# A change to a kernel

A Trainium2 kernel in raw Bass. Each change is traced through the code before it is run; then its result is given, and at the end why.

## The inputs

From the reference program:

~~~python
kernel_name = 'mk_adaln_d1_jaxref_r8_5b7c06'
~~~

The reference program's inputs, by name, type and shape:

~~~text
L0_attn_u: float32 [32, 256, 128]
L0_attn_pre_norm_w: float32 [128]
L0_attn_in_proj_w: float32 [384, 128]
L0_attn_short_w: float32 [384, 1, 3]
L0_attn_short_b: float32 [384]
L0_attn_log_poles: float32 [128, 16, 1]
L0_attn_residues: float32 [128, 16]
L0_attn_D_skip: float32 [128]
L0_attn_out_proj_w: float32 [128, 128]
L0_attn_post_norm_w: float32 [128]
L0_attn_l1_w: float32 [336, 128]
L0_attn_l2_w: float32 [336, 128]
L0_attn_l3_w: float32 [128, 336]
L0_ffn_gate_w: float32 [2, 128]
L0_ffn_w1: float32 [2, 128, 512]
L0_ffn_b1: float32 [2, 512]
L0_ffn_w2: float32 [2, 512, 128]
L0_ffn_b2: float32 [2, 128]
L0_ffn_sw1: float32 [128, 512]
L0_ffn_sb1: float32 [512]
L0_ffn_sw2: float32 [512, 128]
L0_ffn_sb2: float32 [128]
L0_c: float32 [32, 128]
L0_wmod: float32 [128, 768]
~~~

## The kernel

This version passes the check below. Parts that the changes do not touch are left out, as marked.

~~~python
from contextlib import ExitStack
import concourse.bass as bass
from concourse import mybir
F32 = mybir.dt.float32
F32R = mybir.dt.float32r
BF16 = mybir.dt.bfloat16
ALU = mybir.AluOpType
ACT = mybir.ActivationFunctionType
ds = bass.ds
P = 128
LN_EPS = 1e-5
RMS_EPS = 1e-6
TILES = 4
GT = TILES * P
def pack_columns(widths):
    at, out = 0, {}
    for name, w in widths:
        out[name] = (at, at + w)
        at += w
    return out, at
def setup_columns(batch, poles, length):
    return pack_columns([("cT", batch), ("residues", poles), ("log_poles", poles), ("d_skip", 1),
# ... lines 23 to 38 stand in the diff
    PARTS = 3
    REG = PARTS * CG * NT
    HW = 3 * P
    SLOTS = 5
    EARLY = SLOTS - 1
    HALF = CG // 2
    LAST = NCG - 1
    assert length == 2 * P and ff % FFC == 0 and FW <= P and NCG % SLOTS == 1
    sc, setup_w = setup_columns(batch, poles, length)
    wc, weights_w = weight_columns(hidden)
# ... lines 49 to 54 stand in the diff
        def sem(name):
# ... lines 56 to 62 stand in the diff
        w_hi = sb("w_hi", [P, split_w], F32R)
        w_lo = sb("w_lo", [P, split_w], F32R)
        res = sb("res", [P, TOK])
# ... lines 66 to 70 left out
        mv = sb("mv", [P, TILES * 2])
        rstd = sb("rstd", [P, TILES])
        sumsq = sb("sumsq", [P, TILES])
# ... lines 74 to 79 stand in the diff
            toep_early = sb1("toep_early", EARLY * 2 * half_w, BF16)
            with ExitStack() as phase1_only:
                def sb0(name, width, dt=F32):
                    return phase1_only.enter_context(nc.sbuf_tensor(name, [P, width], dt))
                win_x1 = sb0("win_x1", P)
                win_taps = sb0("win_taps", 6 * P)
                silu_c = sb0("silu_c", batch)
                mod1 = sb0("mod1", SEQ * 2 * P)
# ... lines 88 to 100 stand in the diff
        def W(name):
            return w_sb[:, wc[name][0]:wc[name][1]]
        ident = C("ident")
# ... lines 104 to 111 left out
        mod_sb = y_all[0:batch, mod_at:mod_at + MOD * P]
        bias2 = y_all[0:batch, mod_at + MOD * P:mod_at + (MOD + 3) * P]
        sign = y_all[0:batch, mod_at + (MOD + 3) * P:mod_at + (MOD + 5) * P]
        taps_row = y_all[:, mod_at + (MOD + 5) * P:mod_at + (MOD + 11) * P]
# ... lines 116 to 129 stand in the diff
        def toeplitz_half(i):
            t, at = (toep_early, i) if i < 2 * EARLY else (toep_late, i - 2 * EARLY)
            return t[:, at * half_w:(at + 1) * half_w]
        block = ctx.enter_context(nc.Block())
        x_tok = x.rearrange("(t p) c -> p t c", p=P)
        xin3 = xin[:, :].rearrange("p (t c) -> p t c", c=P)
        out_tok = out.rearrange("(t p) c -> p t c", p=P)
        res3 = res[:, :].rearrange("p (t c) -> p t c", c=P)
        def hold(engine, name, value):
            engine.wait_ge(S[name], value)
            engine.sem_inc(passed[str(engine.engine)], 1)
        def tok(s, j):
            return res[:, ds(s * GT + j * P, P)]
        def group(s):
            return res[:, ds(s * GT, GT)]
# ... lines 145 to 154 left out
        def mod_rows(first, count, s):
            v = mod_dram.ap()[ds(s * SEQ, SEQ), first * P:(first + count) * P]
            return bass.AP(tensor=v.tensor, offset=v.offset, ap=[[0, P]] + [list(d) for d in v.ap])
        def mod_tile(t, row, rows, b):
            at = (b * rows + row) * P
            return t[:, at:at + P]
        def per_sequence(t, row, rows):
            v = t[:, :].rearrange("p (b r c) -> p b r c", b=SEQ, r=rows)[:, :, row:row + 1, :]
            return v.to_broadcast([P, SEQ, TILES // SEQ, P])
        def tiles(ap):
            return ap.rearrange("p (b q c) -> p b q c", b=SEQ, c=P)
        def phase1(engine, step, setup_part=None):
# ... lines 167 to 175 left out
        def z_bank(n, odd_step, lag):
            return bank[(1, 5)[(odd_step + lag) % 2] + n]
        def has(s, g_lag, loop):
# ... lines 179 to 187 stand in the diff
            engine.wait_ge(S["y_act"], NCG // SLOTS * Y_ACT + 2)
# ... lines 189 to 200 stand in the diff
                src = bass.AP(tensor=rows.tensor, offset=first * P, ap=[[0, partitions], [1, count * P]])
                sp.dma_start(dst, src).then_inc(S["rows_in"], 16)
            sp.dma_start(cst[:, :], setup[:, 0:setup_w - length]).then_inc(S["setup_in"], 16)
            sp.dma_start(wmod_sb, wmod).then_inc(S["wmod_in"], 16)
            sp.dma_start(time, setup[:, setup_w - length:]).then_inc(S["time_in"], 16)
            row_copies(bias2, 0, 3, batch)
            row_copies(taps_row, 3, 6, P)
            sp.dma_start(win_sb, win).then_inc(S["win_in"], 16)
# ... lines 209 to 215 stand in the diff
                tiles_of = slice(first * TILES, end * TILES)
                sp.dma_start(res3[:, tiles_of, :], x_tok[:, tiles_of, :]).then_inc(S[done], 16)
            def load_mod1(s):
                sp.wait_ge(S["h_s"], s)
                sp.dma_start(mod1[:, :], mod_rows(0, 2, s)).then_inc(S["mod1_in"], 16)
# ... lines 221 to 224 left out
            sp.dma_start(w_sb[:, :], weights).then_inc(S["w_in"], 16)
            sp.dma_start(l3_sb[:, :], l3w).then_inc(S["w_in"], 16)
            sp.wait_ge(S["filt_ready"], 1)
# ... lines 228 to 230 left out
            def load_toeplitz(cg, slot, half):
                src = filt_dram.ap()[ds(cg * CG + half * HALF, HALF), 0:1]
                rows = bass.AP(tensor=src.tensor, offset=src.offset, ap=[[1, P], [HW, HALF * PARTS], [1, 2 * P]])
                dst = toeplitz_half(2 * slot + half).rearrange("p (r k) -> p r k", k=2 * P)
# ... lines 235 to 241 left out
            sp.wait_ge(S["zx2_s"], NG)
            sp.wait_ge(S["xvT_s"], NG)
            for h in range(2):
                load_toeplitz(EARLY, EARLY, h)
            def refill(r, slot):
                for h in range(2):
                    sp.wait_ge(S["conv_mm"], ((r - 1) * SLOTS + slot) * 2 + h + 1)
                    load_toeplitz(r * SLOTS + slot, slot, h)
            with sp.Fori(1, NCG // SLOTS) as r:
                for slot in range(SLOTS):
# ... lines 252 to 277 stand in the diff
            act.wait_ge(S["setup_in"], 16)
            act.activation(silu_c[:, :], C("cT"), ACT.Silu).then_inc(S["silu"], 1)
            act.wait_ge(S["time_in"], 16)
            for n in range(poles):
                lp = C("log_poles")[:, n:n + 1]
                act.activation(decay[n], time, ACT.Exp, scale=lp).then_inc(S["decay_done"], 1)
            act.wait_ge(S["raw_in"], 16)
# ... lines 285 to 288 left out
            act.activation(w_hi[:, raw_w:], ident, ACT.Identity, scale=0.0, bias=gate_diff[:, :]).then_inc(S["w_hi_s"], 1)
            def step(s, odd, loop=False):
# ... lines 291 to 305 left out
                if has(s, 3, loop):
                    for n, (k, dst, scale) in enumerate(((1, acc1, C("short_w")[:, 5:6]), (2, accv, 1.0))):
# ... lines 308 to 310 left out
                        act.activation(dst[:, :], z_bank(n, odd, 3)[:, :], ACT.Identity, scale=scale,
                                       bias=C("short_b")[:, k:k + 1]).then_inc(S["acc_s"], 1)
                if has(s, 3, loop):
                    hold(act, "zx2_s", s - 2)
                    act.activation(x2T[:, ds((s - 3) * GT, GT)], bank[3][:, :], ACT.Identity,
                                   bias=C("short_b")[:, 0:1]).then_inc(S["x2_s"], 1)
# ... lines 317 to 319 left out
            def setup_part(s):
                if s == P1_LAG - 1:
                    act.wait_ge(S["mod_out"], 16)
                    act.wait_ge(S["filt_out"], 16)
# ... lines 324 to 326 left out
            def put(cg, b):
                hold(act, "conv_mm", 2 * (cg + 1))
                act.activation(y_all[:, ds(cg * (REG // 2), CG * NT)], CB[b][:, :], ACT.Copy).then_inc(S["y_act"], 1)
            act.sem_inc(S["y_act"], 1)
            with act.Fori(0, NCG // SLOTS) as r:
# ... lines 332 to 372 stand in the diff
            dve.wait_ge(S["setup_in"], 16)
            dve.tensor_tensor(gate_diff[:, :], C("gate")[:, 1:2], C("gate")[:, 0:1], ALU.subtract).then_inc(S["gate_set"], 1)
            dve.wait_ge(S["mod_mm"], 1)
            m = bank[5][0:batch, :]
            m2 = bank[6][0:batch, 0:2 * P]
            def row(n, count=1):
                return mod_sb[:, n * P:(n + count) * P]
            dve.wait_ge(S["rows_in"], 32)
# ... lines 381 to 388 left out
            dve.tensor_tensor(bias2[:, 0:P], bias2[:, 0:P], bias2[:, P:2 * P], ALU.add).then_inc(S["mod_a"], 1)
# ... lines 390 to 400 left out
            dve.tensor_tensor(row(5), row(6), bias2[:, 0:P], ALU.mult).then_inc(S["mod_ready"], 1)
# ... lines 402 to 410 left out
            dve.wait_ge(S["filt_acc"], poles)
            dve.tensor_tensor(filt, filt, filt_r, ALU.add).then_inc(S["filt_sum"], 1)
            dve.wait_ge(S["filt_sum"], 1)
            dve.tensor_tensor(filt[:, 0:1], filt[:, 0:1], C("d_skip"), ALU.add).then_inc(S["filt_d"], 1)
            def scale_win():
                dve.wait_ge(S["win_in"], 16)
                dve.wait_ge(S["rows_in"], 32)
                dve.tensor_scalar(win_x1[:, :], win_sb[:, P:2 * P], C("pre_w"), None, ALU.mult)
                for k in range(3):
                    for n, at_w in enumerate((0, 2 * P)):
                        at = (3 * n + k) * P
# ... lines 422 to 427 stand in the diff
                dve.wait_ge(S["filt_d"], 1)
                dve.tensor_copy(taps[0], filt).then_inc(S["filt_1"], 1)
                dve.wait_ge(S["filt_1"], 1)
                dve.tensor_tensor(filt_r, filt, taps[0], ALU.subtract).then_inc(S["filt_2"], 1)
# ... lines 432 to 434 left out
                dve.tensor_tensor(taps[2], filt_r, taps[1], ALU.subtract).then_inc(S["filt_ready"], 1)
            high = w_hi[:, :].bitcast(F32)
            def split_weights():
                dve.wait_ge(S["w_hi_s"], 1)
# ... lines 439 to 450 stand in the diff
                    i = dve.scalar_tensor_tensor(dst(j), cent(j), rstd[:, j:j + 1],
                                                 mod_tile(rows, shift_row[0], shift_row[1], j * P // length),
                                                 ALU.mult, ALU.add)
                return i
# ... lines 455 to 463 left out
            def step(s, odd, loop=False):
# ... lines 465 to 487 left out
            dve.sem_inc(S["rest_s"], 1)
# ... lines 489 to 492 left out
            def put(cg, b):
                dve.wait_ge(S["conv_mm"], 2 * (cg + 1))
                dve.tensor_copy(y_all[:, ds(cg * (REG // 2), CG * NT)], CB[b][:, :]).then_inc(S["y_dve"], 1)
            dve.sem_inc(S["y_dve"], 1)
            with dve.Fori(0, NCG // SLOTS) as r:
                for b in range(1, SLOTS, 2):
# ... lines 499 to 555 stand in the diff
            pool.memset(filt_p, 0.0).then_inc(S["filt_zero"], 1)
            pool.memset(half[:, :], -0.5).then_inc(S["half_set"], 1)
            pool.wait_ge(S["half_set"], 1)
            pool.wait_ge(S["mod_out"], 16)
            def inverse_root(dst, src, mul, eps, mid, done, n):
                pool.tensor_scalar(dst, src, mul, eps, ALU.mult, ALU.add).then_inc(S[mid], 1)
                pool.wait_ge(S[mid], n)
                pool.tensor_tensor(dst, dst, half[:, :], ALU.pow).then_inc(S[done], 1)
            var = mv[:, :].rearrange("p (j k) -> p j k", k=2)[:, :, 1]
            def step(s, odd, loop=False):
                if has(s, 0, loop):
                    hold(pool, "mvar1", s + 1)
                    if has(s, 1, loop):
                        hold(pool, "h_s", s)
                    inverse_root(rstd[:, :], var, 1.0, LN_EPS, "veps1", "rstd1_s", s + 1)
                if has(s, 1, loop):
                    hold(pool, "sumsq1_s", s)
                    if has(s, 2, loop):
                        hold(pool, "hnorm_s", s - 1)
                    inverse_root(rms[:, :], sumsq[:, :], 1.0 / P, RMS_EPS, "meps1", "rms1_s", s)
                if has(s, 3, loop):
                    pool.wait_ge(S["conv_s"], s - 2)
                    pool.wait_ge(S["acc_s"], (s - 2) * 2)
                    if has(s, 4, loop):
                        pool.wait_ge(S["trx"], s - 3)
                    a, v, dst = (t[:, :].rearrange("p (j t) -> p j t", t=P) for t in (acc1, accv, xvT))
                    pool.tensor_tensor(dst[:, :, ::-1], a, v, ALU.mult).then_inc(S["xvT_s"], 1)
                if has(s, 4, loop):
                    pool.wait_ge(S["rest_s"], s - 2)
                    pool.tensor_copy(xv_part(1, s - 4), packed(rest[:, :])).then_inc(S["xv2_s"], 1)
# ... lines 586 to 609 stand in the diff
                        if isinstance(s, int) and s == 0:
# ... lines 611 to 636 stand in the diff
                return i
            def by_sequence(ap):
                return ap.rearrange("p (b t) -> p b t", t=length)
# ... lines 640 to 646 left out
            def step(s, odd, loop=False):
                if has(s, 2, loop):
                    pe.wait_ge(S["hnorm_s"], s - 1)
                    if has(s, 3, loop):
                        pe.wait_ge(S["hT_s"], s - 2)
                    transposes(bank[0], hnorm).then_inc(S["trh"], 1)
                if has(s, 4, loop):
                    pe.wait_ge(S["xvT_s"], s - 3)
                    pe.wait_ge(S["rest_s"], s - 3)
                    transposes(bank[4], xvT).then_inc(S["trx"], 1)
                if has(s, 3, loop):
                    if has(s, 4, loop):
                        pe.wait_ge(S["x2_s"], s - 3)
                    with_taps(bank[3], hT[1 - odd], 0).then_inc(S["zx2_s"], 1)
                if has(s, 2, loop):
                    pe.wait_ge(S["hT_s"], s - 1)
                    if has(s, 4, loop):
                        pe.wait_ge(S["conv_s"], s - 3)
                    pe.matmul(z_bank(0, odd, 2)[:, :], win_x1[:, :], hT[odd][:, :], start=True, stop=True).then_inc(S["z_s"], 1)
                    if has(s, 4, loop):
                        pe.wait_ge(S["acc_s"], (s - 3) * 2)
                    with_taps(z_bank(1, odd, 2), hT[odd], 3).then_inc(S["z_s"], 1)
# ... lines 669 to 671 left out
            def convolve(r, slot):
# ... lines 673 to 676 left out
                dst = CB[slot][:, :].rearrange("p (c b h) -> p c b h", c=CG, h=2)
                for c in range(CG):
                    if c % HALF == 0:
                        pe.wait_ge(toep_in[2 * slot + c // HALF], (r + 1) * 16)
                    T = toeplitz_half(2 * slot + c // HALF)
                    first = True
                    for part_t in range(PARTS):
                        for part_x in range(PARTS - part_t):
                            at_x = (r * SLOTS + slot) * REG + part_x * CG * NT + c * NT
                            last = part_t == PARTS - 1
                            rows = xv[:, ds(at_x, NT)].rearrange("p (b h) -> p b h", h=2)
# ... lines 688 to 692 left out
                            first = False
                    if c % HALF == HALF - 1:
                        i.then_inc(S["conv_mm"], 1)
            with pe.Fori(0, NCG // SLOTS) as r:
                for slot in range(SLOTS):
                    convolve(r, slot)
# ... lines 699 to 785 stand in the diff
    from concourse.bass_utils import run_bass_kernel_spmd
    a = {k.removeprefix("L0_"): np.asarray(v) for k, v in inputs.items()}
    u = a["attn_u"]
    batch, length, d = u.shape
    poles, ff, hidden = a["attn_residues"].shape[1], a["attn_l1_w"].shape[0], a["ffn_sw1"].shape[1]
    f = np.float32
    def chunks(w, rows):
        return w.reshape(-1, rows, w.shape[-1]).transpose(1, 0, 2).reshape(rows, -1)
    setup = np.concatenate([
# ... lines 795 to 797 left out
        np.broadcast_to(np.arange(length, dtype=f), (d, length))], axis=1)
    downs = [a["ffn_sw2"], a["ffn_w2"][1], a["ffn_w2"][0]]
# ... lines 800 to 807 stand in the diff
                                a["attn_short_w"][2 * d:, 0, :].T.reshape(-1)]),
    }
    arrays = {k: np.ascontiguousarray(v) for k, v in arrays.items()}
# ... lines 811 to 817 stand in the diff
~~~

## The check

Each version is built for the chip and then run in the instruction-level simulator with its race detector on. The run must end, and the outputs must be finite and agree with the reference within bounds. A version can fail by a data race, a semaphore race, a deadlock, NaN or inf, wrong values, a read of memory that it has not written, or a refusal by the build. The simulator fills memory that was never written with NaN and refuses most reads of bytes that still belong to an earlier tile.

## Change 1, to the kernel above

~~~diff
--- before.py
+++ after.py
@@ -23,16 +23,17 @@
                          ("short_w", 9), ("short_b", 3), ("pre_w", 1), ("post_w", 1), ("gate", 2),
                          ("ident", P), ("time", length)])
 def weight_columns(hidden):
-    return pack_columns([("out", P), ("down", 3 * hidden), ("up_b", 3 * hidden // P)])
+    return pack_columns([("out", P), ("up_b", 3 * hidden // P)])
 def split_columns(ff, hidden):
     return pack_columns([("l1", ff), ("l2", ff), ("up", 3 * hidden), ("gate", P)])
-def adaln_block(nc, x, setup, wmod, win, weights, raw, l3w, rows, out, batch, length, poles, ff, hidden):
+def adaln_block(nc, x, setup, wmod, win, weights, downs, raw, l3w, rows, out, batch, length, poles, ff, hidden):
     TOK = batch * length
     NG = TOK // GT
     NT = TOK // P
     SEQ = GT // length
     FFC = 3
     FW = ff // FFC
+    HC = hidden // P
     UP = 3 * hidden // P
     CG = 8
     NCG = P // CG
@@ -49,6 +50,7 @@
     fc, split_w = split_columns(ff, hidden)
     raw_w = split_w - P
     MOD = 7
+    RING = 4
     with ExitStack() as ctx:
         def sb(name, shape, dt=F32):
             return ctx.enter_context(nc.sbuf_tensor(name, shape, dt))
@@ -56,7 +58,7 @@
             return ctx.enter_context(nc.semaphore(name))
         bank = [ctx.enter_context(nc.psum_tensor(f"bank{i}", [P, 512], F32)) for i in range(8)]
         filt_dram = nc.dram_tensor("filter_parts", [P, PARTS * HW], BF16)
-        mod_dram = nc.dram_tensor("modulation", [batch, MOD * P], F32)
+        mod_dram = nc.dram_tensor("modulation", [batch, 5 * P], F32)
         cst = sb("cst", [P, setup_w - length])
         w_sb = sb("w_sb", [P, weights_w])
         l3_sb = sb("l3_sb", [FW, FFC * P])
@@ -74,6 +76,7 @@
         rms = sb("rms", [P, TILES])
         half = sb("half", [P, TILES])
         gate_diff = sb("gate_diff", [P, 1])
+        gT = sb("gT", [P, 2 * batch])
         with ExitStack() as early:
             def sb1(name, width, dt=F32):
                 return early.enter_context(nc.sbuf_tensor(name, [P, width], dt))
@@ -88,13 +91,16 @@
                 hT = [sb0(f"hT{i}", GT) for i in range(2)]
                 hnorm, acc1, accv, xvT, rest = (sb0(n, GT) for n in ("hnorm", "acc1", "accv", "xvT", "rest"))
             toep_late = sb1("toep_late", 2 * half_w, BF16)
-        hid = sb("hid", [P, UP * GT])
+        hid_hi, hid_lo = (sb(f"hid_{h}", [P, RING * GT], F32R) for h in ("hi", "lo"))
+        hid = sb("hid", [P, RING * GT])
+        down_raw = hid[:, 0:UP * P]
+        w_down = [sb(f"w_down_{h}", [P, UP * P], F32R) for h in ("hi", "lo")]
         mlp = sb("mlp", [FW, FFC * GT])
-        yx, y2, yc, xin, ffo, cent2 = (sb(n, [P, GT]) for n in ("yx", "y2", "yc", "xin", "ffo", "cent2"))
+        yx, y2, yc, xin, ffoT, cent2 = (sb(n, [P, GT]) for n in ("yx", "y2", "yc", "xin", "ffoT", "cent2"))
         znorm = hn2 = yx
         zT, h2T, h2T1, h2T0 = ([sb(f"{n}_{h}", [P, GT], F32R) for h in ("hi", "lo")] for n in ("zT", "h2T", "h2T1", "h2T0"))
-        mod3 = sb("mod3", [P, SEQ * 4 * P])
-        modg = sb("modg", [P, SEQ * P])
+        mod3 = sb("mod3", [P, SEQ * 3 * P])
+        g_now = sb("g_now", [P, 2 * SEQ])
         junk2 = sb("junk2", [P, GT], BF16)
         def C(name):
             return cst[:, sc[name][0]:sc[name][1]]
@@ -116,14 +122,15 @@
         win_sb = y_all[:, mod_at + (MOD + 11) * P:mod_at + (MOD + 14) * P]
         raw_sb = x2T[:, TOK - raw_w:TOK]
         wmod_sb = x2T[:, TOK - raw_w - 6 * P:TOK - raw_w]
-        names = """setup_in time_in wmod_in win_in raw_in w_in x_in0 x_in1 x_in2 rows_in mod_out filt_out silu mod_mm mod_a mod_b mod_c mod_ready
+        names = """down_in setup_in time_in wmod_in win_in raw_in w_in x_in0 x_in1 x_in2 rows_in mod_out filt_out silu mod_mm mod_a mod_b mod_c mod_ready
         half_set decay_done filt_acc filt_zero filt_sum filt_d filt_1 filt_2 filt_3 filt_ready win_scaled w_hi_s w_lo_s gate_set
         mod1_in bn1 mvar1 veps1 rstd1_s cent_s h_s sumsq1_s meps1 rms1_s hnorm_s trh hT_s z_s zx2_s acc_s x2_s tap1 conv_s
         xvT_s trx xv1_s rest_s xv2_s rest_free
         conv_mm y_act y_dve
         yc_s trY yx_s up_mm up_act up_dve outp y2_s sumsq2 meps2 rms2 znorm_s trZ zT_hi zT_lo l3_mm xu_g xu_s ag_s xn_s
-        bn2 mvar2 veps2 rstd2_s cent2_s h2_s trH h2T_hi h2T_lo router x1_s x0_s down_mm down_free addb fin
-        xin_in mod3_in modg_in stored""".split()
+        gT_mm gT_s wd_hi wd_lo lo_dve lo_pool down_s ffoT_s trO g_now_s
+        bn2 mvar2 veps2 rstd2_s cent2_s h2_s trH h2T_hi h2T_lo router x1_s x0_s fin
+        xin_in mod3_in stored""".split()
         S = {n: sem(n) for n in names}
         toep_in = [sem(f"toep_in{i}") for i in range(2 * SLOTS)]
         passed = {str(e.engine): sem(f"passed{i}") for i, e in enumerate((nc.scalar, nc.vector, nc.gpsimd))}
@@ -179,9 +186,10 @@
             return loop or 0 <= s - g_lag < NG
         def phase3(engine, step):
             step(0, True, False)
-            with engine.Fori(1, NG) as s:
-                step(s, True, True)
-            step(NG, False, True)
+            step(1, True, True)
+            with engine.Fori(2, NG) as s:
+                step(s, True, True, done=True)
+            step(NG, False, True, done=True)
         CB = bank[3:8]
         Y_ACT, Y_DVE = (SLOTS + 1) // 2, SLOTS // 2
         def all_y(engine):
@@ -189,12 +197,48 @@
             engine.wait_ge(S["y_dve"], NCG // SLOTS * Y_DVE + 1)
         def copy_y(engine, s):
             engine.tensor_copy(by_channel(yc[:, :]), y_group(s)).then_inc(S["yc_s"], 1)
-        KS = UP + 2 * FFC
+        BEFORE = 7
+        MLP = 2 * FFC
+        KS = UP + MLP
         UB = bank[4:8]
-        def up_filled(s, k):
-            return s * KS - UP + k + 1
-        def up_emptied(s, k):
-            return s * (KS // 2) - UP // 2 + k // 2 + 1
+        DVE_FULL = (1, 2, 3)
+        LO_POOL = (8,)
+        def ffn_place(k):
+            return k if k < BEFORE else k + MLP
+        FFN_PLACES = [ffn_place(k) for k in range(UP)]
+        MLP_PLACES = [BEFORE + j for j in range(MLP)]
+        ALL = sorted(FFN_PLACES + MLP_PLACES)
+        BY_ACT = set(FFN_PLACES + MLP_PLACES[0::2])
+        BY_DVE = set([ffn_place(k) for k in DVE_FULL] + MLP_PLACES[1::2])
+        def places(s):
+            if isinstance(s, int) and s == 0:
+                return MLP_PLACES
+            return FFN_PLACES if isinstance(s, int) and s == NG else ALL
+        def count(kind, s, q):
+            here = sum(1 for i in places(s) if i in kind and i <= q)
+            if isinstance(s, int) and s == 0:
+                return here
+            return sum(1 for i in MLP_PLACES if i in kind) + (s - 1) * len(kind) + here
+        def filled(s, q):
+            return count(set(ALL), s, q)
+        def same_bank_before(s, q):
+            here = [i for i in places(s) if i < q and i % 4 == q % 4]
+            if here:
+                return s, here[-1]
+            if isinstance(s, int) and s == 0:
+                return None
+            return s - 1, [i for i in places(s - 1) if i % 4 == q % 4][-1]
+        def slot_used(s, k):
+            return (s - 1) * UP + k - RING + 1
+        LO_DVE = [k for k in range(UP) if k not in LO_POOL]
+        def ring(t, k):
+            return t[:, (k % RING) * GT:(k % RING + 1) * GT]
+        def low_of_hidden(engine, s, k):
+            engine.wait_ge(S["up_act"], count(BY_ACT, s, ffn_place(k)))
+            if k in DVE_FULL:
+                engine.wait_ge(S["up_dve"], count(BY_DVE, s, ffn_place(k)))
+            engine.tensor_tensor(ring(hid_lo, k), ring(hid, k), ring(hid_hi, k).bitcast(F32),
+                                 ALU.subtract).then_inc(S["lo_pool" if k in LO_POOL else "lo_dve"], 1)
         @block.sync
         def _(sp):
             def row_copies(dst, first, count, partitions):
@@ -209,7 +253,7 @@
             sp.dma_start(res3[:, 0:P1_LAG * TILES, :], x_tok[:, 0:P1_LAG * TILES, :]).then_inc(S["x_in0"], 16)
             sp.dma_start(raw_sb, raw).then_inc(S["raw_in"], 16)
             sp.wait_ge(S["mod_ready"], 1)
-            sp.dma_start(mod_dram.ap(), mod_sb).then_inc(S["mod_out"], 16)
+            sp.dma_start(mod_dram.ap(), mod_sb[:, 0:5 * P]).then_inc(S["mod_out"], 16)
             sp.wait_ge(S["mod_out"], 16)
             sp.dma_start(mod1[:, :], mod_rows(0, 2, 0)).then_inc(S["mod1_in"], 16)
             def load_x(first, end, done):
@@ -252,26 +296,24 @@
                     refill(r, slot)
             refill(NCG // SLOTS, 0)
             sp.wait_ge(S["conv_mm"], 2 * LAST)
+            sp.dma_start(down_raw, downs).then_inc(S["down_in"], 16)
             sp.dma_start(xin3, x_tok[:, 0:TILES, :]).then_inc(S["xin_in"], 16)
-            sp.dma_start(mod3[:, :], mod_rows(2, 4, 0)).then_inc(S["mod3_in"], 16)
-            def step(s, mixer, ffn, last=False):
-                if mixer and not last:
-                    sp.wait_ge(S["xn_s"], s + 1)
-                    sp.dma_start(xin3, x_tok[:, ds((s + 1) * TILES, TILES), :]).then_inc(S["xin_in"], 16)
-                    sp.wait_ge(S["addb"], s + 1)
-                    sp.dma_start(mod3[:, :], mod_rows(2, 4, s + 1)).then_inc(S["mod3_in"], 16)
-                if ffn:
-                    sp.wait_ge(S["fin"], s)
-                    sp.dma_start(out_tok[:, ds((s - 1) * TILES, TILES), :], res3[:, ds((s - 1) * TILES, TILES), :]).then_inc(S["stored"], 16)
-                if mixer:
-                    if ffn:
-                        sp.wait_ge(S["down_free"], s + 1)
-                    sp.dma_start(modg[:, :], mod_rows(6, 1, s)).then_inc(S["modg_in"], 16)
-            step(0, True, False)
-            with sp.Fori(1, NG - 1) as s:
-                step(s, True, True)
-            step(NG - 1, True, True, last=True)
-            step(NG, False, True)
+            sp.dma_start(mod3[:, :], mod_rows(2, 3, 0)).then_inc(S["mod3_in"], 16)
+            def load(s):
+                sp.wait_ge(S["xn_s"], s + 1)
+                sp.dma_start(xin3, x_tok[:, ds((s + 1) * TILES, TILES), :]).then_inc(S["xin_in"], 16)
+                sp.wait_ge(S["h2_s"], s + 1)
+                sp.dma_start(mod3[:, :], mod_rows(2, 3, s + 1)).then_inc(S["mod3_in"], 16)
+            def store(g):
+                sp.wait_ge(S["fin"], g + 1)
+                sp.dma_start(out_tok[:, ds(g * TILES, TILES), :], res3[:, ds(g * TILES, TILES), :]).then_inc(S["stored"], 16)
+            load(0)
+            load(1)
+            with sp.Fori(2, NG - 1) as s:
+                store(s - 2)
+                load(s)
+            for g in range(NG - 3, NG):
+                store(g)
             sp.wait_ge(S["stored"], 16 * NG)
         @block.scalar
         def _(act):
@@ -332,41 +374,61 @@
                 for b in range(0, SLOTS, 2):
                     put(r * SLOTS + b, b)
             put(LAST, 0)
+            act.wait_ge(S["w_in"], 32)
+            act.wait_ge(S["down_in"], 16)
+            act.activation(w_down[0][:, :], down_raw, ACT.Copy).then_inc(S["wd_hi"], 1)
             def relu(s, k):
-                act.wait_ge(S["up_mm"], up_filled(s, k))
-                act.activation(hid[:, k * GT:(k + 1) * GT], UB[k % 4][:, :], ACT.Relu,
-                               bias=W("up_b")[:, k:k + 1]).then_inc(S["up_act"], 1)
-            def step3(s, mixer, ffn):
+                q = ffn_place(k)
+                act.wait_ge(S["up_mm"], filled(s, q))
+                if not (isinstance(s, int) and slot_used(s, k) <= 0):
+                    act.wait_ge(S["down_s"], slot_used(s, k))
+                outs = (hid_hi,) if k in DVE_FULL else (hid, hid_hi)
+                for t in outs:
+                    i = act.activation(ring(t, k), UB[q % 4][:, :], ACT.Relu, bias=W("up_b")[:, k:k + 1])
+                i.then_inc(S["up_act"], 1)
+            def step3(s, mixer, ffn, done=False):
                 if ffn:
                     relu(s, 0)
-                    relu(s, 2)
                 if mixer:
                     act.wait_ge(S["y2_s"], s + 1)
                     for j in range(TILES):
                         i = act.activation(junk2[:, j * P:(j + 1) * P], y2[:, j * P:(j + 1) * P], ACT.Square, accum_out=sumsq[:, j:j + 1])
                     i.then_inc(S["sumsq2"], 1)
                 if ffn:
-                    relu(s, 4)
-                    relu(s, 6)
+                    for k in (1, 2, 3):
+                        relu(s, k)
                 if mixer:
                     act.wait_ge(S["rms2"], s + 1)
                     for j in range(TILES):
                         i = act.activation(znorm[:, j * P:(j + 1) * P], y2[:, j * P:(j + 1) * P], ACT.Copy, scale=rms[:, j:j + 1])
                     i.then_inc(S["znorm_s"], 1)
                 if ffn:
-                    relu(s, 8)
+                    relu(s, 4)
                 if mixer:
                     act.wait_ge(S["trZ"], s + 1)
                     act.activation(zT[0][:, :], bank[1][:, :], ACT.Copy).then_inc(S["zT_hi"], 1)
                 if ffn:
-                    relu(s, 10)
+                    for k in range(5, BEFORE):
+                        relu(s, k)
                 if mixer:
                     for n in range(FFC):
-                        k = UP + 2 * n
-                        act.wait_ge(S["up_mm"], up_filled(s, k))
-                        act.activation(mlp[:, n * GT:(n + 1) * GT], UB[k % 4][0:FW, :], ACT.Gelu_apprx_tanh).then_inc(S["up_act"], 1)
+                        q = MLP_PLACES[2 * n]
+                        act.wait_ge(S["up_mm"], filled(s, q))
+                        act.activation(mlp[:, n * GT:(n + 1) * GT], UB[q % 4][0:FW, :], ACT.Gelu_apprx_tanh).then_inc(S["up_act"], 1)
+                if ffn:
+                    for k in range(BEFORE, UP):
+                        relu(s, k)
+                if mixer:
                     act.wait_ge(S["trH"], s + 1)
                     act.activation(h2T[0][:, :], bank[1][:, :], ACT.Copy).then_inc(S["h2T_hi"], 1)
+                if ffn:
+                    act.wait_ge(S["down_s"], s * UP)
+                    act.wait_ge(S["g_now_s"], s)
+                    for b in range(SEQ):
+                        of_b = slice(b * length, (b + 1) * length)
+                        i = act.activation(ffoT[:, of_b], bank[3][:, of_b], ACT.Identity, scale=g_now[:, 2 * b + 1:2 * b + 2],
+                                           bias=g_now[:, 2 * b:2 * b + 1])
+                    i.then_inc(S["ffoT_s"], 1)
             phase3(act, step3)
         @block.vector
         def _(dve):
@@ -422,6 +484,10 @@
                         i = dve.scalar_tensor_tensor(win_taps[:, at:at + P], win_sb[:, at_w:at_w + P], C("pre_w"), taps_row[:, at:at + P],
                                                      ALU.mult, ALU.mult)
                 i.then_inc(S["win_scaled"], 1)
+                dve.wait_ge(S["gT_mm"], 1)
+                for k in range(2):
+                    i = dve.tensor_copy(gT[:, :].rearrange("p (b k) -> p k b", k=2)[:, k, :], bank[4][:, k * batch:(k + 1) * batch])
+                i.then_inc(S["gT_s"], 1)
             def split_filter():
                 taps = [filt_p[:, n * HW + P - 1:n * HW + P - 1 + length] for n in range(PARTS)]
                 dve.wait_ge(S["filt_zero"], 1)
@@ -439,12 +505,14 @@
                 dve.scalar_tensor_tensor(w_lo[:, 0:2 * ff], raw_sb[:, 0:2 * ff], C("post_w"), high[:, 0:2 * ff], ALU.mult, ALU.subtract)
                 dve.scalar_tensor_tensor(w_lo[:, raw_w:], high[:, raw_w:], -1.0, gate_diff[:, :].to_broadcast([P, P]), ALU.mult, ALU.add)
                 dve.tensor_tensor(w_lo[:, 2 * ff:raw_w], raw_sb[:, 2 * ff:], high[:, 2 * ff:raw_w], ALU.subtract).then_inc(S["w_lo_s"], 1)
-            def normalise(s, dst, cent, rows, scale_row, shift_row, tag, rstd_tag):
+            def normalise(s, dst, cent, rows, scale_row, shift_row, tag, rstd_tag, meanwhile=None):
                 for j in range(TILES):
                     i = dve.scalar_tensor_tensor(cent(j), tok(s, j), mv[:, 2 * j:2 * j + 1],
                                                  mod_tile(rows, scale_row[0], scale_row[1], j * P // length),
                                                  ALU.subtract, ALU.mult)
                 i.then_inc(S[tag], 1)
+                if meanwhile:
+                    meanwhile()
                 dve.wait_ge(S[tag], s + 1)
                 dve.wait_ge(S[rstd_tag], s + 1)
                 for j in range(TILES):
@@ -499,57 +567,74 @@
                     put(r * SLOTS + b, b)
             all_y(dve)
             copy_y(dve, 0)
+            dve.wait_ge(S["wd_hi"], 1)
+            dve.tensor_tensor(w_down[1][:, :], down_raw, w_down[0][:, :].bitcast(F32), ALU.subtract).then_inc(S["wd_lo"], 1)
             def relu(s, k):
-                dve.wait_ge(S["up_mm"], up_filled(s, k))
-                dve.tensor_scalar(hid[:, k * GT:(k + 1) * GT], UB[k % 4][:, :], W("up_b")[:, k:k + 1], 0.0,
-                                  ALU.add, ALU.max).then_inc(S["up_dve"], 1)
+                q = ffn_place(k)
+                dve.wait_ge(S["up_mm"], filled(s, q))
+                if not (isinstance(s, int) and slot_used(s, k) <= 0):
+                    dve.wait_ge(S["down_s"], slot_used(s, k))
+                dve.tensor_scalar(ring(hid, k), UB[q % 4][:, :], W("up_b")[:, k:k + 1], 0.0, ALU.add, ALU.max).then_inc(S["up_dve"], 1)
             def low_part(parts, src, done):
                 dve.tensor_tensor(parts[1][:, :], src, parts[0][:, :].bitcast(F32), ALU.subtract).then_inc(S[done], 1)
-            def step3(s, mixer, ffn):
+            def finish(g):
+                dve.wait_ge(S["trO"], g + 1)
+                dve.tensor_tensor(group(g), group(g), bank[3][:, :], ALU.add).then_inc(S["fin"], 1)
+            def step3(s, mixer, ffn, done=False):
                 if mixer:
                     dve.wait_ge(S["trY"], s + 1)
                     dve.tensor_tensor(yx[:, :], bank[0][:, :], x2T[:, ds(s * GT, GT)], ALU.mult).then_inc(S["yx_s"], 1)
                 if ffn:
                     dve.wait_ge(S["router"], s)
                     for h in range(2):
-                        i = dve.scalar_tensor_tensor(h2T1[h][:, :], bank[2][:, :], 0.0, h2T[h][:, :].bitcast(F32), ALU.is_gt, ALU.mult)
+                        i = dve.scalar_tensor_tensor(h2T1[h][:, :], bank[1][:, :], 0.0, h2T[h][:, :].bitcast(F32), ALU.is_gt, ALU.mult)
                     i.then_inc(S["x1_s"], 1)
-                    relu(s, 1)
                 if mixer:
                     dve.wait_ge(S["outp"], s + 1)
                     dve.tensor_tensor(y2[:, :], bank[2][:, :], group(s), ALU.add).then_inc(S["y2_s"], 1)
-                if ffn:
-                    for k in (3, 5, 7, 9):
+                if done:
+                    finish(s - 2)
+                if ffn:
+                    low_of_hidden(dve, s, 0)
+                    for k in DVE_FULL:
                         relu(s, k)
+                        low_of_hidden(dve, s, k)
+                    for k in (4, 5):
+                        low_of_hidden(dve, s, k)
                 if mixer:
                     dve.wait_ge(S["zT_hi"], s + 1)
                     low_part(zT, bank[1][:, :], "zT_lo")
                 if ffn:
-                    relu(s, 11)
+                    low_of_hidden(dve, s, 6)
                 if mixer:
                     for n in range(FFC):
-                        k = UP + 2 * n + 1
-                        dve.wait_ge(S["up_mm"], up_filled(s, k))
-                        dve.wait_ge(S["up_act"], up_emptied(s, k - 1))
+                        q = MLP_PLACES[2 * n + 1]
+                        dve.wait_ge(S["up_mm"], filled(s, q))
+                        dve.wait_ge(S["up_act"], count(BY_ACT, s, q))
                         m = mlp[:, n * GT:(n + 1) * GT]
-                        dve.tensor_tensor(m, UB[k % 4][0:FW, :], m, ALU.mult).then_inc(S["up_dve"], 1)
+                        dve.tensor_tensor(m, UB[q % 4][0:FW, :], m, ALU.mult).then_inc(S["up_dve"], 1)
+                if ffn:
+                    low_of_hidden(dve, s, 7)
+                if mixer:
                     dve.wait_ge(S["l3_mm"], s + 1)
                     dve.wait_ge(S["xu_s"], s + 1)
-                    dve.tensor_tensor(tiles(y2[:, :]), tiles(bank[2][:, :]), per_sequence(mod3, 0, 4), ALU.mult).then_inc(S["ag_s"], 1)
+                    dve.tensor_tensor(tiles(y2[:, :]), tiles(bank[2][:, :]), per_sequence(mod3, 0, 3), ALU.mult).then_inc(S["ag_s"], 1)
                     dve.wait_ge(S["ag_s"], s + 1)
                     dve.tensor_tensor(group(s), y2[:, :], xin[:, :], ALU.add).then_inc(S["xn_s"], 1)
                     hold(dve, "xn_s", s + 1)
                     statistics(s, "bn2", "mvar2")
-                    normalise(s, lambda j: hn2[:, j * P:(j + 1) * P], lambda j: cent2[:, j * P:(j + 1) * P], mod3, (1, 4), (2, 4), "cent2_s", "rstd2_s").then_inc(S["h2_s"], 1)
+                    normalise(s, lambda j: hn2[:, j * P:(j + 1) * P], lambda j: cent2[:, j * P:(j + 1) * P], mod3, (1, 3), (2, 3),
+                              "cent2_s", "rstd2_s", (lambda: low_of_hidden(dve, s, 9)) if ffn else None).then_inc(S["h2_s"], 1)
+                elif ffn:
+                    low_of_hidden(dve, s, 9)
+                if ffn:
+                    for k in (10, 11):
+                        low_of_hidden(dve, s, k)
                 if mixer:
                     dve.wait_ge(S["h2T_hi"], s + 1)
                     low_part(h2T, bank[1][:, :], "h2T_lo")
-                if ffn:
-                    dve.wait_ge(S["down_mm"], s)
-                    dve.wait_ge(S["modg_in"], s * 16)
-                    dve.tensor_tensor(tiles(ffo[:, :]), tiles(bank[3][:, :]), per_sequence(modg, 0, 1), ALU.mult).then_inc(S["down_free"], 1)
-            dve.sem_inc(S["down_free"], 1)
             phase3(dve, step3)
+            finish(NG - 1)
         @block.gpsimd
         def _(pool):
             pool.sem_inc(S["rest_free"], 1)
@@ -586,24 +671,21 @@
                     pool.wait_ge(S["xv2_s"], s - 3)
                     pool.tensor_tensor(xv_part(2, s - 4), packed(rest[:, :]), xv_part(1, s - 4), ALU.subtract).then_inc(S["rest_free"], 1)
             phase1(pool, step)
-            def finish(g):
-                pool.wait_ge(S["down_free"], g + 2)
-                pool.wait_ge(S["addb"], g + 1)
-                pool.tensor_tensor(group(g), group(g), ffo[:, :], ALU.add).then_inc(S["fin"], 1)
             def step3(s, mixer, ffn, done=False, last=False):
                 if ffn:
                     pool.wait_ge(S["x1_s"], s)
                     for h in range(2):
                         i = pool.tensor_tensor(h2T0[h][:, :], h2T[h][:, :].bitcast(F32), h2T1[h][:, :].bitcast(F32), ALU.subtract)
                     i.then_inc(S["x0_s"], 1)
-                if done:
-                    finish(s - 2)
+                    if done:
+                        pool.wait_ge(S["ffoT_s"], s - 1)
+                    pool.tensor_copy(g_now[:, :], gT[:, ds((s - 1) * 2 * SEQ, 2 * SEQ)]).then_inc(S["g_now_s"], 1)
                 if mixer:
                     hold(pool, "sumsq2", s + 1)
                     inverse_root(rms[:, :], sumsq[:, :], 1.0 / P, RMS_EPS, "meps2", "rms2", s + 1)
                     pool.wait_ge(S["mod3_in"], (s + 1) * 16)
                     pool.wait_ge(S["xin_in"], (s + 1) * 16)
-                    pool.tensor_tensor(tiles(cent2[:, :]), tiles(y2[:, :]), per_sequence(mod3, 0, 4), ALU.mult).then_inc(S["xu_g"], 1)
+                    pool.tensor_tensor(tiles(cent2[:, :]), tiles(y2[:, :]), per_sequence(mod3, 0, 3), ALU.mult).then_inc(S["xu_g"], 1)
                     pool.wait_ge(S["xu_g"], s + 1)
                     pool.tensor_tensor(xin[:, :], xin[:, :], cent2[:, :], ALU.add).then_inc(S["xu_s"], 1)
                     if not last:
@@ -611,26 +693,30 @@
                             all_y(pool)
                         pool.wait_ge(S["trY"], s + 1)
                         copy_y(pool, s + 1)
+                if ffn:
+                    for k in LO_POOL:
+                        low_of_hidden(pool, s, k)
+                if mixer:
                     hold(pool, "mvar2", s + 1)
                     inverse_root(rstd[:, :], var, 1.0, LN_EPS, "veps2", "rstd2_s", s + 1)
-                    pool.wait_ge(S["h2_s"], s + 1)
-                    for j in range(TILES):
-                        i = pool.tensor_tensor(tok(s, j), tok(s, j), mod_tile(mod3, 3, 4, j * P // length), ALU.add)
-                    i.then_inc(S["addb"], 1)
             step3(0, True, False)
             step3(1, True, True)
             with pool.Fori(2, NG - 1) as s:
                 step3(s, True, True, done=True)
             step3(NG - 1, True, True, done=True, last=True)
             step3(NG, False, True, done=True)
-            finish(NG - 1)
         @block.tensor
         def _(pe):
             pe.wait_ge(S["silu"], 1)
             pe.wait_ge(S["wmod_in"], 16)
             pe.matmul(bank[5][0:batch, :], silu_c[:, :], wmod_sb[:, 0:512], start=True, stop=True)
             pe.matmul(bank[6][0:batch, 0:256], silu_c[:, :], wmod_sb[:, 512:768], start=True, stop=True).then_inc(S["mod_mm"], 1)
+            pe.wait_ge(S["mod_ready"], 1)
+            for k, row in enumerate((5, 6)):
+                i = pe.transpose(bank[4][:, k * batch:(k + 1) * batch], mod_sb[:, row * P:(row + 1) * P], ident[0:batch, 0:batch])
+            i.then_inc(S["gT_mm"], 1)
             pe.wait_ge(S["win_scaled"], 1)
+            pe.wait_ge(S["gT_s"], 1)
             def transposes(dst, src):
                 for j in range(TILES):
                     i = pe.transpose(dst[:, j * P:(j + 1) * P], src[:, j * P:(j + 1) * P], ident)
@@ -699,87 +785,101 @@
             convolve(NCG // SLOTS, 0)
             pe.wait_ge(S["w_lo_s"], 1)
             pe.wait_ge(S["w_in"], 32)
-            def up_free(s, k):
-                before = (s, k - 4) if k >= 4 else (s - 1, KS - 2 + k if k < 2 else KS - 6 + k)
-                if isinstance(s, int) and s == 0 and k - 4 < UP:
+            pe.wait_ge(S["wd_lo"], 1)
+            def bank_free(s, q):
+                before = same_bank_before(s, q)
+                if before is None:
                     return
-                pe.wait_ge(S["up_act" if k % 2 == 0 else "up_dve"], up_emptied(*before))
+                if before[1] in BY_ACT:
+                    pe.wait_ge(S["up_act"], count(BY_ACT, *before))
+                if before[1] in BY_DVE:
+                    pe.wait_ge(S["up_dve"], count(BY_DVE, *before))
             def split_matmul(dst, column, width, src):
                 for w, x, first, last in ((w_hi, src[0], True, False), (w_hi, src[1], False, False), (w_lo, src[0], False, True)):
                     i = pe.matmul(dst, w[:, column:column + width], x[:, :], start=first, stop=last)
                 return i
-            def up(s, k, src):
-                up_free(s, k)
-                split_matmul(UB[k % 4][:, :], fc["up"][0] + k * P, P, src).then_inc(S["up_mm"], 1)
-            def down(tile, chunks, done=False):
-                for n in chunks:
-                    i = pe.matmul(bank[3][:, tile * P:(tile + 1) * P], hid[:, n * GT + tile * P:n * GT + (tile + 1) * P],
-                                  W("down")[:, n * P:(n + 1) * P], start=n == 0, stop=n == UP - 1)
-                if done:
-                    i.then_inc(S["down_mm"], 1)
-            def step3(s, mixer, ffn):
+            def up(s, first, end=None):
+                for k in range(first, end or first + 1):
+                    q = ffn_place(k)
+                    bank_free(s, q)
+                    split_matmul(UB[q % 4][:, :], fc["up"][0] + k * P, P, (h2T, h2T1, h2T0)[k // HC]).then_inc(S["up_mm"], 1)
+            def down(s, k):
+                if k in LO_POOL:
+                    pe.wait_ge(S["lo_pool"], (s - 1) * len(LO_POOL) + LO_POOL.index(k) + 1)
+                else:
+                    pe.wait_ge(S["lo_dve"], (s - 1) * len(LO_DVE) + LO_DVE.index(k) + 1)
+                hi, lo = (w[:, k * P:(k + 1) * P] for w in w_down)
+                for w, x, n in ((hi, hid_hi, 0), (hi, hid_lo, 1), (lo, hid_hi, 2)):
+                    i = pe.matmul(bank[3][:, :], w, ring(x, k), start=k == 0 and n == 0, stop=k == UP - 1 and n == 2)
+                i.then_inc(S["down_s"], 1)
+            def transpose_output(g):
+                pe.wait_ge(S["ffoT_s"], g + 1)
+                transposes(bank[3], ffoT).then_inc(S["trO"], 1)
+            def step3(s, mixer, ffn, done=False):
                 if mixer:
                     pe.wait_ge(S["yc_s"], s + 1)
                     transposes(bank[0], yc).then_inc(S["trY"], 1)
                 if ffn:
                     pe.wait_ge(S["h2T_hi"], s)
                     pe.wait_ge(S["h2T_lo"], s)
-                    split_matmul(bank[2][:, :], fc["gate"][0], P, h2T).then_inc(S["router"], 1)
-                    for k in range(0, 3):
-                        up(s, k, h2T)
-                    pe.wait_ge(S["x1_s"], s)
+                    split_matmul(bank[1][:, :], fc["gate"][0], P, h2T).then_inc(S["router"], 1)
+                    up(s, 0)
                 if mixer:
                     pe.wait_ge(S["yx_s"], s + 1)
                     for j in range(TILES):
                         i = pe.matmul(bank[2][:, j * P:(j + 1) * P], yx[:, j * P:(j + 1) * P], W("out"), start=True, stop=True)
                     i.then_inc(S["outp"], 1)
-                if ffn:
-                    up(s, 3, h2T)
-                    for k in range(4, 8):
-                        up(s, k, h2T1)
-                    pe.wait_ge(S["x0_s"], s)
-                    for k in range(8, 10):
-                        up(s, k, h2T0)
-                if ffn:
-                    for k in range(10, 12):
-                        up(s, k, h2T0)
+                if done:
+                    transpose_output(s - 2)
+                if ffn:
+                    up(s, 1, 4)
+                    if done:
+                        pe.wait_ge(S["fin"], s - 1)
+                    down(s, 0)
+                    pe.wait_ge(S["x1_s"], s)
+                    up(s, 4)
+                    down(s, 1)
+                    up(s, 5)
+                    down(s, 2)
                 if mixer:
                     pe.wait_ge(S["znorm_s"], s + 1)
                     transposes(bank[1], znorm).then_inc(S["trZ"], 1)
                 if ffn:
-                    pe.wait_ge(S["down_free"], s)
-                    pe.wait_ge(S["up_act"], up_emptied(s, 6))
-                    pe.wait_ge(S["up_dve"], up_emptied(s, 7))
-                    down(0, range(0, 7))
+                    down(s, 3)
+                    up(s, 6)
                 if mixer:
                     pe.wait_ge(S["zT_hi"], s + 1)
                     pe.wait_ge(S["zT_lo"], s + 1)
-                    for k in range(UP, KS):
-                        n, name = (k - UP) // 2, ("l1", "l2")[(k - UP) % 2]
-                        up_free(s, k)
-                        split_matmul(UB[k % 4][0:FW, :], fc[name][0] + n * FW, FW, zT).then_inc(S["up_mm"], 1)
-                if ffn:
-                    pe.wait_ge(S["up_act"], up_emptied(s, UP - 2))
-                    pe.wait_ge(S["up_dve"], up_emptied(s, UP - 1))
-                    down(0, range(7, UP))
-                    down(1, range(0, 2))
-                if mixer:
-                    pe.wait_ge(S["up_dve"], up_emptied(s, KS - 1))
+                    for j, q in enumerate(MLP_PLACES):
+                        n, name = j // 2, ("l1", "l2")[j % 2]
+                        bank_free(s, q)
+                        split_matmul(UB[q % 4][0:FW, :], fc[name][0] + n * FW, FW, zT).then_inc(S["up_mm"], 1)
+                if ffn:
+                    up(s, 7)
+                    down(s, 4)
+                if mixer:
+                    pe.wait_ge(S["up_dve"], count(BY_DVE, s, MLP_PLACES[-1]))
                     for j in range(TILES):
                         for n in range(FFC):
                             i = pe.matmul(bank[2][:, j * P:(j + 1) * P], mlp[:, n * GT + j * P:n * GT + (j + 1) * P],
                                           l3_sb[:, n * P:(n + 1) * P], start=n == 0, stop=n == FFC - 1)
                     i.then_inc(S["l3_mm"], 1)
                 if ffn:
-                    down(1, range(2, UP))
-                    down(2, range(UP))
-                    down(3, range(0, 6))
+                    pe.wait_ge(S["x0_s"], s)
+                    up(s, 8)
+                    for k in (5, 6, 7):
+                        down(s, k)
+                        up(s, k + 4)
+                    down(s, 8)
+                    down(s, 9)
                 if mixer:
                     pe.wait_ge(S["h2_s"], s + 1)
                     transposes(bank[1], hn2).then_inc(S["trH"], 1)
                 if ffn:
-                    down(3, range(6, UP), done=True)
+                    down(s, 10)
+                    down(s, 11)
             phase3(pe, step3)
+            transpose_output(NG - 1)
 def kernel(**inputs):
     import numpy as np
     import concourse.bacc as bacc
@@ -800,8 +900,9 @@
     up_b = [a["ffn_sb1"], a["ffn_b1"][1], a["ffn_b1"][0]]
     arrays = {
         "x": u.reshape(batch * length, d), "setup": setup, "wmod": a["wmod"], "win": a["attn_in_proj_w"].T,
-        "weights": np.concatenate([a["attn_out_proj_w"].T] + [chunks(w, P) for w in downs]
+        "weights": np.concatenate([a["attn_out_proj_w"].T]
                                   + [b.reshape(-1, P).T for b in up_b], axis=1),
+        "downs": np.concatenate([chunks(w, P) for w in downs], axis=1),
         "raw": np.concatenate([a["attn_l1_w"].T, a["attn_l2_w"].T, a["ffn_sw1"], a["ffn_w1"][1], a["ffn_w1"][0]], axis=1),
         "l3w": chunks(a["attn_l3_w"].T, ff // 3),
         "rows": np.concatenate([a["ffn_b2"].reshape(-1), a["ffn_sb2"], a["attn_short_w"][:d, 0, :].T.reshape(-1),
@@ -811,7 +912,7 @@
     nc = bacc.Bacc("TRN2", target_bir_lowering=False, num_devices=1)
     aps = {k: nc.dram_tensor(k, v.shape, mybir.dt.from_np(v.dtype), kind="ExternalInput").ap() for k, v in arrays.items()}
     out = nc.dram_tensor("out", (batch * length, d), F32, kind="ExternalOutput").ap()
-    adaln_block(nc, *(aps[k] for k in ("x", "setup", "wmod", "win", "weights", "raw", "l3w", "rows")), out,
+    adaln_block(nc, *(aps[k] for k in ("x", "setup", "wmod", "win", "weights", "downs", "raw", "l3w", "rows")), out,
                 batch, length, poles, ff, hidden)
     r = run_bass_kernel_spmd(nc, [arrays], core_ids=[0])
     return r.results[0]["out"].reshape(batch, length, d)
~~~

### Trace

1. The diff in order.
 - `weight_columns` loses `down`; `downs` becomes an input; `HC`, `RING = 4` appear; `mod_dram` keeps 5 rows; `gT` is added.
 - `hid` becomes three rings of 4 slots; `down_raw` is a view of `hid`; `w_down` hi/lo and `g_now` are added; `ffo` becomes `ffoT`; `mod3` has 3 rows and `modg` goes.
 - Semaphores are renamed, and `phase3` peels step 1.
 - Place arithmetic (`BEFORE`, `MLP_PLACES`, `count`, `same_bank_before`, `slot_used`) replaces `up_filled`/`up_emptied`.
 - SP loads and stores, ACT and DVE relus, and the DVE `finish` change.
 - Pool loses `addb`/`finish` and gains `g_now` and chunk 8. PE gets a split down projection into bank 3 and an output transpose.

2. Shapes. `CB[b][:, :]` is 512 wide and is copied to `CG * NT` columns, so NT = 64, TOK = 8192, batch = 32, NG = 16, SEQ = 2. Twelve chunks give hidden = 512, UP = 12, HC = 4. FFN places are 0..6 and 13..17; MLP places are 7..12. BY_ACT has 15 members, BY_DVE has 6.

3. Space, in bytes per partition. The late region is three rings 24576, `w_down` 12288, `mlp` 6144, six work tiles 12288, eight split tiles 16384, `mod3` 3072, `junk2` 1024, `g_now` 16: 75792. Persistent tiles: `res` and `x2T` 65536, `y_all` 49152 (16 regions of 1536 bf16), `w_hi`/`w_lo` 19456 if ff = 384, `l3_sb` 1536, `w_sb` 560, `cst` 4*(177+2*poles), `gT` 256, small printed ones about 100. With 16 poles the total is near 213.2 kB against about 212,800. With ff = 342 it is near 212.5 kB. The Trainium skill's SBUF page gives only about 208 KiB usable. Lines 66 to 70 are not printed, so this stays open; growth of the persistent and late tiles together over the old version is about 4.3 KB.

4. Staging of `down_raw`. Does the DMA after `conv_mm` >= 30 hit a live Toeplitz slot? Each half is 6 KiB. If the late tiles start where `toep_early` did, `hid` begins at 16 KiB, and the last group reads slot 0 at 0..12 KiB. Slot 1, at 12..24 KiB, ended with the 30th increment. ACT writes `w_down[0]` after `put(LAST, 0)` has waited for 32, and after `down_in`. DVE subtracts after `wd_hi`. The first `relu(1, 0)` overwrites `hid` only after `up_mm`, issued by PE behind `pe.wait_ge(S["wd_lo"], 1)`. Closed.

5. `gT`. PE transposes rows 5 and 6 after `mod_ready` into bank 4, DVE copies after `gT_mm`, and PE waits for `gT_s` before phase 1 reuses bank 4. Pairs (b, k) put the bias at 2b and the scale at 2b+1, matching `g_now`. Pool rewrites `g_now` at s >= 2 after `ffoT_s` >= s-1. Closed.

6. Counts. For s = 1, `filled(1, 0)` = 6+0+1 = 7, PE's seventh fill. For s = 2, place 13: 6+18+14 = 38, the right ordinal. At s = 16 only FFN places remain: `filled(16, 13)` = 6+270+8 = 284, the right ordinal. `bank_free(1, 0)` gives (0, 12), `up_dve` >= 3, the three step-0 products. Place 17 in bank 5 looks back to 13; at s = NG place 15 looks back to 3 and waits for both readers.

7. Ring. `slot_used(2, 0)` = 12-4+1 = 9, the down of chunk 8 of step 1, the last user of slot 0. `slot_used(1, 4)` = 1. `LO_DVE` has 11 entries, and DVE issues 0..7, 9, 10, 11 in that order; Pool issues 8. Each down waits for its low part, and so for the readers of `hid`.

8. Can step s lock? PE: router, up0, outp, trO, up1..3, `fin`, down0, up4, down1, up5, down2, then `znorm_s`. ACT reaches znorm after relu 1..3, which need nothing later. DVE's low 5 waits for ACT's relu 5 behind trZ; PE issues trZ after down2, needing only low 2. `up(s, 6)` precedes zT. relu 11 needs down7, whose low 7 follows the products. Low 8 on Pool precedes `mvar2`; low 9 sits before DVE's `rstd2_s` wait; down9 precedes trH. down10 needs low 10 after `h2_s`, which waits for nothing on PE. No cycle; the last step is the same without the mixer waits.

9. Removed waits. Pool lost `h2_s` before rewriting `cent2`, but `x1_s` >= s in the next step comes from DVE after that normalisation. `mod3` is reloaded after `h2_s`, which follows Pool's `xu_s`. `fin` on DVE precedes the store, and 1 + 1 + 13 loads cover groups 1..15 while stores cover 0..15. Bank 1 carries router, trZ and trH, separated by `x1_s`, `zT_lo` and `h2T_lo`. Bank 3 passes down, ACT, trO, DVE, with `fin` before down0.

10. Values. `w_down` chunk as weights and ring as moving operand give channels by tokens; three passes sum into one group with start only at k = 0, n = 0. ACT scales per channel and per sequence, PE transposes back, DVE adds. Input order `HC` = 4 matches `downs`. Values hold.

11. Do two engines touch one PSUM bank at once? For chunks 1, 2, 3, ACT's `relu` reads `UB[q % 4]` into `hid_hi`, and DVE's `relu` reads the same bank into `hid`. Both wait on `up_mm` `filled(s, q)` and on `down_s`; neither waits for the other. The Trainium skill's PSUM page counts concurrent ScalarE and VectorE reads of one bank and quadrant as a collision. The earlier pairs on one bank were ordered: `low_part` waits for `zT_hi` or `h2T_hi`. The bytes are only read, so an ordinary overlap test with one writer finds nothing; a bank test counting reads would report it.

12. Weighing. Counts, rings and waits close, with the riskiest reuse, the ring slot, closed by `slot_used`. Two places stay open: the unordered read pair of step 11, schedule-dependent and harmful only under a bank test that counts reads, and the space sum, whose missing terms could tip either way and would be met first at build. The sizing (three rings exactly replacing `hid`, gates moved to `gT`) is consistent with a fit. The forecast leans to a pass, with the bank pair as the main alternative.

Verdict before the run: it passes the check (chance of passing: 60 in 100).

### Result

The version failed with a data race.

~~~text
PsumBankConflict: PSUM bank conflict (core 0): Activation READ(bank5) and the earlier DVE READ(bank5) both use PSUM bank 5, partitions 0-31, and nothing orders them: the earlier instruction is DVE instruction #394 and engine Activation is only synchronized with DVE instructions through #392.
Prior Instruction I-1465 : DVE TensorScalarPtr wait:S[up_mm]>=8 out=[dt.float32@hid_set+512:[[2048, 128], [1, 512]]] in=[dt.float32@bank5_set:[[512, 128], [1, 512]], dt.float32@w_sb_set+129:[[140, 128], [1, 1]], 0] op0=AluOpType.add reverse0=False op1=AluOpType.max reverse1=False apply_transpose=False is_tensor_scalar_addr=False is_scalar_tensor_tensor=False is_tensor_tensor_scan=False negate_second_output=False  update:S[up_dve]++1
Current Instruction I-746 : ACT Activation wait:S[up_mm]>=8 out=[dt.float32r@hid_hi_set+512:[[2048, 128], [1, 512]]] in=[dt.float32@bank5_set:[[512, 128], [1, 512]], dt.float32@w_sb_set+129:[[140, 128], [1, 1]], 1, 0] func=ActivationFunctionType.Relu  update:S[up_act]++1
~~~

## Trying a fix

Step 11 found this: DVE's `relu` read of bank5 and ACT's, both behind `up_mm` >= 8, are chunk 1 of step 1, unordered. One wait in DVE's `relu` orders chunks 1, 2 and 3; ACT never waits there for DVE's `relu`.

~~~diff
--- before.py
+++ after.py
@@ -575,4 +575,5 @@
                 if not (isinstance(s, int) and slot_used(s, k) <= 0):
                     dve.wait_ge(S["down_s"], slot_used(s, k))
+                dve.wait_ge(S["up_act"], count(BY_ACT, s, q))
                 dve.tensor_scalar(ring(hid, k), UB[q % 4][:, :], W("up_b")[:, k:k + 1], 0.0, ALU.add, ALU.max).then_inc(S["up_dve"], 1)
             def low_part(parts, src, done):
~~~

ACT's increment for the chunk comes after its bank read, so DVE reads second, and `bank_free` makes PE wait for both before refilling. The same count already guards `low_of_hidden` right after, and ACT reaches relu 3 without a later DVE result, so no cycle appears. The build evidently fitted the memory. The remaining risk is a fault later in the loop or in the final values that this stop hid; the traced counts make a pass likely. Chance of passing: 84 in 100.

The patched version passed the check.

The run confirms that ordering DVE's read behind ACT's cures the conflict; the patched version was not run on a chip. It gives up the overlap of the two reads in chunks 1 to 3. The cause's "ACT never waits there for DVE's `relu`" holds only for the same chunk: `up_mm` and `down_s` can stand behind DVE's `relu` of earlier chunks. The reverse order would also separate the reads.

## Why change 1 failed

The Trainium skill's PSUM page decides the case: two engines on one bank and quadrant must be ordered, and it measured ScalarE-read with VectorE-read raising `PSUM_COLLISION`, mostly with wrong data. On a chip the two reads could return wrong values where they overlap in time. Before the change, the even and odd `relu` calls gave each FFN fill one reader.

The trace in hindsight. Step 11 found the exact pair and stated that "neither waits for the other". Step 12 then discounted it as "schedule-dependent and harmful only under a bank test that counts reads". The page that step 11 cites describes behaviour of the silicon. The check asks whether anything orders the accesses, so no lucky timing excuses them. `act.wait_ge(S["up_mm"], filled(s, q))` beside `dve.wait_ge(S["up_mm"], filled(s, q))` on the same `UB[q % 4]` settled it before the run.

Step 3 left space open. The message comes from a run, so the kernel fitted, and the byte total near 213.2 kB rested on guessed values of `poles` and `ff`. The counts in steps 6 and 7 recompute correctly. Step 4 misplaces the end of Toeplitz slot 1: its last group is 11, which ends with the 24th increment of `conv_mm`, and the 30th belongs to group 14 in slot 4; the wait for 30 covers both. Step 8 says that `h2_s` "waits for nothing on PE", which is false: it stands behind `l3_mm` and the fills of chunks 8 and 9. PE issues all of these before its own wait for `h2_s`, so they close no cycle. Step 11 is the only fault that the trace named, and the patched version does not have it.

To carry over. When a change makes ScalarE and VectorE both access the same PSUM bank and quadrant, look for a wait, or a chain of waits, that orders one access before the other; a shared wait on the fill does not order them, and read against read counts as a conflict.
